# A change to a kernel

A Trainium2 kernel in raw Bass. Each change is traced through the code before it is run; then its result is given, and at the end why.

## The inputs

The reference program's inputs, by name, type and shape:

~~~text
x: float32 [6250, 256]
src: int32 [100000]
dst: int32 [100000]
L0_gnn_weight: float32 [256, 256]
L0_gnn_attn_l: float32 [4, 64]
L0_gnn_attn_r: float32 [4, 64]
L0_ffn_router_w: float32 [8, 256]
L0_ffn_w1: float32 [8, 256, 256]
L0_ffn_b1: float32 [8, 256]
L0_ffn_w2: float32 [8, 256, 256]
L0_ffn_b2: float32 [8, 256]
~~~

## The kernel

This version passes the check below. Parts that the changes do not touch are left out, as marked.

~~~python
import itertools
import concourse.bass as bass
from concourse import mybir
from contextlib import ExitStack
N, D, H, C, E = 6250, 256, 4, 64, 8
P = 128
KT = D // P
TILES = -(-N // P)
GT = 7
GROUPS = TILES // GT
LAST = N - (P - 1) * TILES
TAIL = N - (TILES - 1) * P
EPS = 1e-5
SLOPE = 0.01
SPLIT = 64.0
UNSPLIT = 1.0 / (SPLIT * SPLIT)
H_SPLIT = 8.0
H_UNSPLIT = 1.0 / (H_SPLIT * SPLIT)
# ... lines 19 to 22 left out
RING = 2 * GT
# ... lines 24 to 26 left out
EXT = D + 2 * H
EARLY = 3
XT_RING = 3
PACE = 5
HEAD_PIECES = 2
VARS = 2 * GT + GT
XPAIRS = -(-GT // 2)
assert HEAD_PIECES + 2 * GROUPS == PIECES
EDGES = 100000
assert P * TILES <= EDGES
assert TILES == GROUPS * GT and 0 < LAST < TILES and TAIL <= P
# ... lines 38 to 51 left out
NP = len(PAIRS)
# ... lines 53 to 60 left out
X2_RING = 4
SCATTER_LAG = 7
PACK = 4
WORDS = -(-TILES // PACK)
EXTRA_WORDS = -(-EXTRAS // PACK)
# ... lines 66 to 71 stand in the diff
    ALU = mybir.AluOpType
    ACT = mybir.ActivationFunctionType
    X = mybir.AxisListType.X
    ENG = mybir.EngineType
    table = nc.dram_tensor("token_table", (P * TILES, ROW), fp32, kind="Internal").ap()
    ctx = ExitStack()
    with ctx:
        def sb(name, shape, dt=fp32):
            return ctx.enter_context(nc.sbuf_tensor(name, shape, dt))
        def sem(name):
            return ctx.enter_context(nc.semaphore(name))
        def sems(name, n):
            return [sem(f"{name}{i}") for i in range(n)]
        bank = [ctx.enter_context(nc.psum_tensor(f"bank{i}", [P, 512], fp32)) for i in range(8)]
        ident = sb("ident", [P, P])
        before = sb("before", [P, P])
        before16 = sb("before16", [P, P], fp16)
        ones16 = sb("ones16", [P, P], fp16)
# ... lines 90 to 104 left out
        eights = sb("eights", [P, P], fp16)
# ... lines 106 to 120 left out
        b2_in = sb("b2_in", [64, E, D])
        b2_hi = sb("b2_hi", [64, E, D], fp16)
        b2_parts = sb("b2_parts", [P, E, D], fp16)
        w_hi = [sb(f"w{n}_hi", [P, E, KT, D], fp16) for n in (1, 2)]
        w_lo = [sb(f"w{n}_lo", [P, E, KT, D], fp16) for n in (1, 2)]
# ... lines 126 to 141 left out
        hot = work[:, 0:n_hot].bitcast(fp16).rearrange("p (t n) -> p t n", t=TILES)
        at = n_hot
        tile_val = work[:, at:at + n_val].bitcast(fp16).rearrange("p (t n q) -> p t n q", t=TILES, n=2)
        at += n_val
        tile_hot = work[:, at:at + n_val // 2 + 1].bitcast(fp16)[:, 0:n_val].rearrange("p (t q) -> p t q", t=TILES)
        at += n_val // 2 + 1
        picked = work[:, at:at + TILES * NP].rearrange("p (t n) -> p t n", t=TILES)
# ... lines 149 to 152 left out
        x2T = work[:, at:at + X2_RING * D].bitcast(fp16).rearrange("p (r h d) -> p r h d", r=X2_RING, h=2)
# ... lines 154 to 179 left out
        gap = sb("gap", [P, GT])
        gap_exp = sb("gap_exp", [P, GT])
        gap_sum = sb("gap_sum", [P, GT])
        share = sb("share", [P, 2, GT])
# ... lines 184 to 191 stand in the diff
        totals = sb("totals", [NP, P])
        start_row = sb("start_row", [P, NP])
        start_col = sb("start_col", [NP, 1])
        place = sb("place", [P, TILES])
# ... lines 196 to 213 left out
        h_hi = sb("h_hi", [P, RINGS, D], fp16)
        h_lo = sb("h_lo", [P, RINGS, D], fp16)
        s_const = sem("constants_made")
# ... lines 217 to 220 left out
        s_small = sem("small_inputs_loaded")
# ... lines 222 to 232 left out
        s_b2_hi = sem("second_biases_hi")
# ... lines 234 to 240 left out
        s_xT = sem("edge_tile_in_sbuf")
        s_proj = sem("edge_tile_projected")
        s_xta = sem("projection_in_sbuf")
# ... lines 244 to 249 left out
        s_logit = sem("logits_done")
        s_scaled = sem("logits_scaled")
        s_gap = sem("logit_gap")
        s_gapexp = sem("logit_gap_exp")
# ... lines 254 to 260 stand in the diff
        v_r = sem("vector_route_chain")
        v_s = sem("vector_stats_chain")
        s_total = sem("totals_done")
        s_totals_sb = sem("totals_in_sbuf")
        s_start = sem("starts_done")
# ... lines 266 to 304 left out
            def ready(self):
                at_least(self.eng, self.s, self.n)
            def __call__(self, ins):
                self.n += 1
                return ins.then_inc(self.s, 1)
        def x_rows(ap, g):
            return ap[0:(P - 1) * TILES, :].rearrange("(p t) d -> p t d", t=TILES)[:, g * GT:(g + 1) * GT, :]
# ... lines 312 to 317 stand in the diff
            return range(HEAD_PIECES + 2 * g, HEAD_PIECES + 2 * g + 2)
        def piece(n):
            return n % 2, n // 2
        def load_edges(eng, n, edge):
# ... lines 322 to 337 left out
        def _(sp):
# ... lines 339 to 359 left out
            for n in pieces_of(0):
# ... lines 361 to 365 left out
            for g in range(GROUPS):
                if g + 1 < GROUPS:
# ... lines 368 to 370 left out
                if g + 1 < GROUPS:
                    for n in pieces_of(g + 1):
                        load_piece(n)
            store(GROUPS - 1)
# ... lines 375 to 377 left out
        def _(pool):
            nc.gpsimd.memset(ident[:], 1.0).then_inc(s_const, 1)
            nc.gpsimd.memset(before[:], 1.0).then_inc(s_const, 1)
            nc.gpsimd.memset(spare[:], 1.0).then_inc(s_const, 1)
            nc.gpsimd.memset(b2_parts[:], 0.0).then_inc(s_const, 1)
            nc.gpsimd.memset(eights[:], 0.0).then_inc(s_const, 1)
            nc.gpsimd.memset(ones16[:], 1.0).then_inc(s_const, 1)
            pool.wait_ge(s_const, 1)
            nc.gpsimd.affine_select(out=ident[:], in_=ident[:], compare_op=ALU.is_equal, fill=0.0, base=0,
                                    pattern=[[-1, P]], channel_multiplier=1).then_inc(s_const, 1)
# ... lines 388 to 397 left out
            for t in range(GT):
                gather(t)
                if t == 0:
                    pool.wait_ge(s_const, 2)
                    nc.gpsimd.affine_select(out=before[:], in_=before[:], compare_op=ALU.is_gt, fill=0.0, base=0,
                                            pattern=[[1, P]], channel_multiplier=-1).then_inc(s_const, 1)
                if t == 1:
                    nc.gpsimd.iota(token[:], pattern=[[1, TILES]], base=0, channel_multiplier=TILES,
                                   allow_small_or_imprecise_dtypes=True).then_inc(s_const, 1)
            for t in range(GT, GT + EARLY):
                gather(t)
            for g in range(GROUPS):
                for t in range((g + 1) * GT + EARLY, min((g + 2) * GT + EARLY, TILES)):
                    gather(t)
                if g == 0:
                    nc.gpsimd.iota(iota[:], pattern=[[1, P]], base=0, channel_multiplier=0,
                                   allow_small_or_imprecise_dtypes=True).then_inc(s_const, 1)
                    nc.gpsimd.iota(iota_p[:], pattern=[[1, 1]], base=0, channel_multiplier=1,
                                   allow_small_or_imprecise_dtypes=True).then_inc(s_const, 1)
                    nc.gpsimd.iota(iota_tile[:], pattern=[[P, TILES]], base=0, channel_multiplier=0,
                                   allow_small_or_imprecise_dtypes=True).then_inc(s_const, 1)
# ... lines 419 to 435 left out
            pool.wait_ge(s_store[0], 16 * ((GROUPS + 1) // 2))
            pool.wait_ge(s_store[1], 16 * (GROUPS // 2))
# ... lines 438 to 445 left out
        def _(act):
# ... lines 447 to 450 left out
            act.dma_start(router_in[:], router_w).then_inc(s_small, 16)
            act.dma_start(b1_in[:], b1.rearrange("e (h f) -> (e h) f", h=KT)).then_inc(s_small, 16)
            for part in (0, 32):
                act.dma_start(b2_in[part:part + 1, :, :], b2.rearrange("(o e) d -> o e d", o=1)).then_inc(s_small, 16)
            def piece_hi(n):
                which, e = piece(n)
                act.wait_ge(s_stage[n % STAGE], 16 * (n // STAGE + 1))
                nc.scalar.activation(w_hi[which][:, e, :, :].rearrange("p k n -> p (k n)"), stage[:, n % STAGE, :],
                                     ACT.Copy, scale=SPLIT).then_inc(s_piece_hi, 1)
            def edge_to_sbuf(t):
                act.wait_ge(s_tr, t + 1)
                nc.scalar.copy(xT[:, t % XT_RING, :, :, :].rearrange("p n k c -> p (n k c)"), bank[t % 2][:]).then_inc(s_xT, 1)
            def projection_to_sbuf(t):
# ... lines 464 to 467 left out
                nc.scalar.copy(xta[:, g % 2, t % GT, :], bank[2 + t % 2][:, 0:EXT]).then_inc(s_xta, 1)
            def edge_exp(g):
                act.wait_ge(s_shift, g + 1)
                nc.scalar.activation(expo[:], shifted[:], ACT.Exp).then_inc(s_exp, 1)
# ... lines 472 to 475 left out
                nc.scalar.copy(x1T[:, begin:end, :, :].rearrange("p t k c -> p (t k c)"),
                               bank[4 + (g * XPAIRS + n) % 2][:, 0:(end - begin) * D]).then_inc(s_x1sb, 1)
            def roots(g):
                act.wait_ge(s_var, g + 1)
# ... lines 480 to 485 stand in the diff
            ring_end = RING * 2 * D
            x_end = ring_end + 2 * GT * D
            def clear(begin, end):
                nc.scalar.activation(flat_acc[:, begin:end].rearrange("p (n c) -> p n c", c=P),
                                     ident[:].unsqueeze(1).to_broadcast([P, (end - begin) // P, P]), ACT.Copy, scale=0.0).then_inc(s_zero, 1)
            act.wait_ge(s_mid, 1)
            for k in range(KT):
                last = nc.scalar.copy(w_ext[:, k, 0:D], bank[4 + k][:, 0:D])
            last.then_inc(s_mid_sb, 1)
            for n in range(HEAD_PIECES):
                piece_hi(n)
            act.wait_ge(s_const, 3)
# ... lines 498 to 503 left out
                    projection_to_sbuf(t - 1)
            projection_to_sbuf(GT - 1)
            for g in range(GROUPS):
                more = g + 1 < GROUPS
# ... lines 508 to 550 stand in the diff
            for g in range(GROUPS):
                act.wait_ge(s_tiled, g + 1)
                nc.scalar.activation(tile_val[:, g * GT:(g + 1) * GT, 0, :], tile_hot[:, g * GT:(g + 1) * GT, :], ACT.Copy,
                                     scale=iota_p[:, 0:1]).then_inc(s_val_p, 1)
                if g in ON_ACT:
                    for t in range(g * GT, (g + 1) * GT):
                        last = nc.scalar.activation(tile_val[:, t, 1, :], tile_hot[:, t, :], ACT.Copy, scale=float(t))
                    last.then_inc(s_val_act, 1)
            act.wait_ge(s_order, 1)
            nc.scalar.copy(order_t[:], bank[1][0:2 * TILES, 0:P]).then_inc(s_order_t, 1)
            def sorted_normal(k):
                act.wait_ge(s_rows[k % ROWS_RING], 16 * (k // ROWS_RING + 1))
                row = rows[:, k % ROWS_RING, :]
                nc.scalar.activation(x2[:, k % X2_RING, :], row[:, 0:D], ACT.Identity,
                                     bias=row[:, SHIFT:SHIFT + 1], scale=row[:, RSTD:RSTD + 1]).then_inc(s_x2, 1)
            def sorted_hi(k):
                act.wait_ge(s_back, k + 1)
                nc.scalar.activation(x2T[:, k % X2_RING, 0, :], bank[6 + k % 2][:, 0:D], ACT.Copy, scale=SPLIT).then_inc(s_sx_hi, 1)
            def hidden(i, bias_of):
# ... lines 570 to 572 left out
                for f in range(KT):
                    last = nc.scalar.activation(h32[:, i % RINGS, f * P:(f + 1) * P], bank[i % RINGS][:, f * P:(f + 1) * P], ACT.Gelu,
                                                bias=bias_of(f), scale=UNSPLIT)
                last.then_inc(s_gelu, 1)
            def hidden_hi(i):
                act.wait_ge(s_gelu, i + 1)
                nc.scalar.activation(h_hi[:, i % RINGS, :], h32[:, i % RINGS, :], ACT.Copy, scale=H_SPLIT).then_inc(s_hhi, 1)
            experts = {}
            def load_experts():
                _, words = nc.values_load_multi_w_load_instructions(
# ... lines 583 to 611 left out
        def _(dve):
            setup = Chain(dve, v_setup)
            nc.vector.memset(centre_off[:], -1.0 / D)
            dve.wait_ge(s_const, 7)
            nc.vector.tensor_scalar(centre[:], ident[:], -1.0 / D, None, ALU.add).then_inc(s_centre, 1)
# ... lines 617 to 625 left out
                nc.vector.memset(steps_uv[0:1, n:n + 1], float(PAIRS[n][0] - a + E * (PAIRS[n][1] - b)))
            for n in range(PACK):
                nc.vector.memset(six_bits[:, :, n], float(64 ** n))
            nc.vector.memset(expert_parts[:], 0.0)
            nc.vector.memset(extra_parts[:], 0.0)
# ... lines 631 to 638 stand in the diff
            dve.sem_inc(s_memsets, 1)
            def piece_lo(n):
                which, e = piece(n)
                dve.wait_ge(s_piece_hi, n + 1)
                nc.vector.scalar_tensor_tensor(out=w_lo[which][:, e, :, :].rearrange("p k n -> p (k n)"), in0=stage[:, n % STAGE, :],
                                               scalar=SPLIT, in1=w_hi[which][:, e, :, :].rearrange("p k n -> p (k n)"),
                                               op0=ALU.mult, op1=ALU.subtract).then_inc(s_piece_lo, 1)
            edge, route, stat = Chain(dve, v_e), Chain(dve, v_r), Chain(dve, v_s)
            wide = [P, GT, E]
            powers = power2[:].unsqueeze(1).to_broadcast(wide)
            def attention_columns():
                dve.wait_ge(s_attn, 32)
                dve.wait_ge(s_mid_sb, 1)
                for n, to in enumerate((w_ext[:, :, D:D + H], w_left[:])):
                    setup.ready()
                    setup(nc.vector.tensor_tensor(attn_prod[:], w_ext[:, :, 0:D].rearrange("p k (h c) -> p k h c", h=H),
                                                  attn[:, n, :, :].unsqueeze(1).to_broadcast([P, KT, H, C]), ALU.mult))
                    setup.ready()
                    setup(nc.vector.tensor_reduce(to, attn_prod[:], X, ALU.add))
                setup.ready()
# ... lines 659 to 667 left out
            def second_biases():
                dve.wait_ge(s_b2_hi, 1)
                setup(nc.vector.scalar_tensor_tensor(out=b2_parts[32:33, :, :].rearrange("p e d -> p (e d)"),
                                                     in0=b2_in[32:33, :, :].rearrange("p e d -> p (e d)"), scalar=SPLIT,
                                                     in1=b2_hi[32:33, :, :].rearrange("p e d -> p (e d)"),
                                                     op0=ALU.mult, op1=ALU.subtract))
            def early_constants():
                dve.wait_ge(s_const, 9)
                setup(nc.vector.tensor_scalar(valid[:], token[:], float(N), None, ALU.is_lt))
                setup(nc.vector.tensor_copy(before16[:], before[:]))
                setup.ready()
                setup(nc.vector.tensor_scalar(shift_out[:], valid[:], 8192.0, -8192.0, ALU.mult, ALU.add))
                dve.sem_inc(s_memsets, 1)
            def pick_constants():
                dve.wait_ge(s_const, 12)
                both = slice(0, 2 * TILES)
                setup(nc.vector.tensor_scalar(part_of[:], iota_p[both, :], float(TILES), None, ALU.is_ge))
                setup.ready()
                setup(nc.vector.scalar_tensor_tensor(out=tile_row[:], in0=part_of[:], scalar=-float(TILES), in1=iota_p[both, :],
                                                     op0=ALU.mult, op1=ALU.add))
                setup(nc.vector.tensor_scalar(tile_step[:], part_of[:], 1.0 - TILES, float(TILES), ALU.mult, ALU.add))
                setup.ready()
                setup(nc.vector.tensor_scalar(pick[:, 0:TILES], iota[both, 0:TILES], tile_row[:, 0:1], tile_step[:, 0:1],
                                              ALU.is_equal, ALU.mult))
            def edge_stats(t):
                dve.wait_ge(s_gather[t % RING], 32 * (t // RING + 1))
                nc.vector.bn_stats(stats[:, t % GT, :], xds[:, t % RING, 0, :])
                nc.vector.bn_stats(stats[:, GT + t % GT, :], xds[:, t % RING, 1, :]).then_inc(s_stat, 1)
            def variances(first, last, tiles):
# ... lines 697 to 708 left out
                nc.vector.tensor_tensor(var[:, these], spread[:, these], apart[:, these], ALU.add).then_inc(s_var, 1)
            def step(g):
                now, past, more = g < GROUPS, g > 0, g + 1 < GROUPS
                b, q = g % 2, 1 - g % 2
                first, last = 0 if now else 2 * GT, VARS
                nxt = (g + 1) * GT
                mine = pair_hot[:, (g - 1) * GT:g * GT, :]
                dve.wait_ge(s_root, g + 1)
                edge(nc.vector.reciprocal(base[:, first:last], root[:, first:last]))
                edge.ready()
                edge(nc.vector.scalar_tensor_tensor(out=newton[:, first:last], in0=base[:, first:last], scalar=-0.5,
                                                    in1=base[:, first:last], op0=ALU.mult, op1=ALU.mult))
                if more:
                    edge_stats(nxt)
                edge.ready()
                edge(nc.vector.tensor_tensor(newton[:, first:last], newton[:, first:last], var[:, first:last], ALU.mult))
                if past:
                    dve.wait_ge(s_logit, g)
                edge.ready()
                edge(nc.vector.scalar_tensor_tensor(out=rstd[:, first:last], in0=newton[:, first:last], scalar=1.5,
                                                    in1=base[:, first:last], op0=ALU.add, op1=ALU.mult))
                if now:
                    dve.wait_ge(s_xta, nxt)
                edge.ready()
                if now:
                    edge(nc.vector.tensor_tensor(scaled[:], xta[:, b, :, D:EXT].rearrange("p t (n h) -> p t n h", n=2),
                                                 rstd[:, 0:2 * GT].rearrange("p (n t) -> p t n", n=2).unsqueeze(3).to_broadcast([P, GT, 2, H]),
                                                 ALU.mult))
                if past:
                    nc.vector.tensor_tensor(logit[:], logit_bank(g - 1), rstd[:, 2 * GT:VARS].unsqueeze(2).to_broadcast(wide),
                                            ALU.mult).then_inc(s_scaled, 1)
                    nc.vector.tensor_copy(row_out[:, q, :, RSTD], rstd[:, 2 * GT:VARS])
                if now:
                    edge.ready()
                    edge(nc.vector.tensor_tensor(score[:], scaled[:, :, 0, :], scaled[:, :, 1, :], ALU.add))
                if past:
                    dve.wait_ge(s_scaled, g)
                    route(nc.vector.tensor_reduce(best[:, 0, :], logit[:], X, ALU.max))
                    nc.vector.scalar_tensor_tensor(out=row_out[:, q, :, SHIFT], in0=mean2[:], scalar=-0.5,
                                                   in1=rstd[:, 2 * GT:VARS], op0=ALU.mult, op1=ALU.mult)
                if now:
# ... lines 750 to 752 left out
                if past:
                    route.ready()
                    route(nc.vector.tensor_tensor(hit[:], logit[:], best[:, 0, :].unsqueeze(2).to_broadcast(wide), ALU.is_equal))
                if now:
                    edge.ready()
                    edge(nc.vector.tensor_reduce(top[:], lrelu[:], X, ALU.max))
                if past:
                    route.ready()
                    route(nc.vector.tensor_tensor(hit[:], hit[:], powers, ALU.mult))
                if now:
                    edge.ready()
                    nc.vector.tensor_tensor(shifted[:], lrelu[:], top[:].unsqueeze(2).to_broadcast([P, GT, H]),
                                            ALU.subtract).then_inc(s_shift, 1)
                if past:
                    route.ready()
# ... lines 768 to 775 stand in the diff
                                                         in0=chosen[:, 0, :, :].rearrange("p t e -> p (t e)"), scalar=LOW,
                                                         in1=logit[:].rearrange("p t e -> p (t e)"), op0=ALU.mult, op1=ALU.add))
                if now:
                    dve.wait_ge(s_exp, g + 1)
                    edge(nc.vector.tensor_reduce(total[:], expo[:], X, ALU.add))
                if past:
                    route.ready()
                    route(nc.vector.tensor_reduce(best[:, 1, :], rest[:], X, ALU.max))
                if now:
                    edge.ready()
                    edge(nc.vector.reciprocal(total[:], total[:]))
                if past:
                    route.ready()
                    nc.vector.tensor_tensor(gap[:], best[:, 1, :], best[:, 0, :], ALU.subtract).then_inc(s_gap, 1)
                    route(nc.vector.tensor_tensor(hit[:], rest[:], best[:, 1, :].unsqueeze(2).to_broadcast(wide), ALU.is_equal))
                if now:
                    edge.ready()
                    edge(nc.vector.tensor_tensor(total[:], total[:], rstd[:, 0:GT], ALU.mult))
                if past:
                    route.ready()
                    route(nc.vector.tensor_tensor(hit[:], hit[:], powers, ALU.mult))
                if now:
                    edge.ready()
                    edge(nc.vector.tensor_tensor(alpha[:], expo[:], total[:].unsqueeze(2).to_broadcast([P, GT, H]), ALU.mult))
                if past:
                    route.ready()
                    route(nc.vector.tensor_reduce(key[:, 1, :], hit[:], X, ALU.max))
                if now:
# ... lines 804 to 809 stand in the diff
                    nc.vector.tensor_tensor(chosen[:, 1, :, :], powers, key[:, 1, :].unsqueeze(2).to_broadcast(wide), ALU.is_equal)
                    if g * GT > LAST:
                        route.ready()
                        route(nc.vector.tensor_tensor(code[:], code[:], valid[:, (g - 1) * GT:g * GT], ALU.mult))
                    route.ready()
                    nc.vector.tensor_tensor(mine, pair_code[:].unsqueeze(1).to_broadcast([P, GT, NP]),
                                            code[:].unsqueeze(2).to_broadcast([P, GT, NP]), ALU.is_equal).then_inc(s_hot, 1)
# ... lines 817 to 831 stand in the diff
                    edge.ready()
                    nc.vector.tensor_tensor(row_out[:, b, :, 0:D].rearrange("p t (h c) -> p t h c", h=H),
                                            xres[:, b, :, :].rearrange("p t (h c) -> p t h c", h=H),
                                            message[:].unsqueeze(2).to_broadcast([P, GT, H, C]), ALU.add).then_inc(s_x1, 1)
                if more:
                    for t in range(2, 5):
                        edge_stats(nxt + t)
                if now:
# ... lines 840 to 843 left out
                if more:
                    edge_stats(nxt + 5)
                if more:
                    edge_stats(nxt + 6)
                if now:
# ... lines 849 to 855 stand in the diff
                    dve.wait_ge(s_rank, g)
                    nc.vector.tensor_tensor(ranked[:], rank_bank, mine, ALU.mult).then_inc(s_ranked, 1)
                    route.ready()
                    route(nc.vector.reciprocal(gap_sum[:], gap_sum[:]))
                    dve.wait_ge(s_ranked, g)
                    nc.vector.tensor_reduce(rank[:, (g - 1) * GT:g * GT], ranked[:], X, ALU.add)
                    route.ready()
                    nc.vector.tensor_scalar(share[:, 0, :], gap_sum[:], H_UNSPLIT, None, ALU.mult)
                    route(nc.vector.scalar_tensor_tensor(out=share[:, 1, :], in0=gap_exp[:], scalar=H_UNSPLIT, in1=gap_sum[:],
                                                         op0=ALU.mult, op1=ALU.mult))
                    route.ready()
                    for n in range(2):
                        ins = nc.vector.tensor_tensor(weighted[:, n, :, :], chosen[:, n, :, :],
                                                      share[:, n, :].unsqueeze(2).to_broadcast(wide), ALU.mult)
                    route(ins)
                    route.ready()
                    nc.vector.tensor_tensor(row_out[:, q, :, COMB:COMB + E], weighted[:, 0, :, :], weighted[:, 1, :, :],
                                            ALU.add).then_inc(s_comb, 1)
            attention_columns()
            edge_stats(0)
            for n in range(HEAD_PIECES):
                piece_lo(n)
            edge_stats(1)
            small_inputs()
            for t in range(2, GT):
                edge_stats(t)
                if t == 3:
                    router_columns()
            variances(0, 2 * GT, GT)
            early_constants()
            for g in range(GROUPS + 1):
# ... lines 887 to 905 stand in the diff
            order_chain(nc.vector.tensor_reduce(place[:], picked[:], X, ALU.add))
            cuts.ready()
            cuts(nc.vector.tensor_scalar(cut_tile[:], cut_tile[:], ROUND, None, ALU.add))
            order_chain.ready()
            order_chain(nc.vector.tensor_tensor(place[:], place[:], rank[:], ALU.add))
            cuts.ready()
            cuts(nc.vector.tensor_scalar(cut_tile[:], cut_tile[:], ROUND, None, ALU.subtract))
            order_chain.ready()
            order_chain(nc.vector.tensor_scalar(tile_of[:], place[:], 1.0 / P, 127.0 / 256.0, ALU.mult, ALU.subtract))
            cuts.ready()
            nc.vector.tensor_scalar(cut_begun[:], cut_tile[0:NP, :], float(P), start_col[:, 0:1], ALU.mult, ALU.is_ge).then_inc(s_cut, 1)
            order_chain.ready()
            order_chain(nc.vector.tensor_scalar(tile_of[:], tile_of[:], ROUND, None, ALU.add))
            cuts(nc.vector.scalar_tensor_tensor(out=cut_lane[:], in0=cut_tile[:], scalar=-float(P), in1=start_row[0:2 * TILES, :],
                                                op0=ALU.mult, op1=ALU.add))
            order_chain.ready()
            order_chain(nc.vector.tensor_scalar(tile_of[:], tile_of[:], ROUND, None, ALU.subtract))
            order_chain.ready()
            order_chain(nc.vector.scalar_tensor_tensor(out=lane_of[:], in0=tile_of[:], scalar=-float(P), in1=place[:],
                                                       op0=ALU.mult, op1=ALU.add))
            def mark_tiles(g):
                sl = slice(g * GT, (g + 1) * GT)
                nc.vector.tensor_tensor(tile_hot[:, sl, :], iota[:, 0:TILES].unsqueeze(1).to_broadcast([P, GT, TILES]),
                                        tile_of[:, sl].unsqueeze(2).to_broadcast([P, GT, TILES]), ALU.is_equal).then_inc(s_tiled, 1)
# ... lines 930 to 932 left out
            order_chain.ready()
            mark_tiles(0)
            for g in range(GROUPS):
                sl = slice(g * GT, (g + 1) * GT)
                if g + 1 < GROUPS:
                    mark_tiles(g + 1)
                if g not in ON_ACT:
                    dve.wait_ge(s_tiled, g + 1)
                    nc.vector.tensor_tensor(tile_val[:, sl, 1, :], tile_hot[:, sl, :],
                                            iota[:, sl].unsqueeze(2).to_broadcast([P, GT, TILES]), ALU.mult).then_inc(s_val_t, 1)
                nc.vector.tensor_tensor(hot[:, sl, :], iota[:].unsqueeze(1).to_broadcast([P, GT, P]),
                                        lane_of[:, sl].unsqueeze(2).to_broadcast([P, GT, P]), ALU.is_equal).then_inc(s_hotted, 1)
                cuts.ready()
                if g == 0:
                    dve.wait_ge(s_cut_n, 1)
                    cuts(nc.vector.tensor_tensor(cut_new[:], bank[3][0:2 * TILES, 0:NP], seen[:], ALU.is_gt))
                if g == 1:
                    cuts(nc.vector.scalar_tensor_tensor(out=cut_new[:], in0=cut_lane[:], scalar=0.0, in1=cut_new[:],
                                                        op0=ALU.is_gt, op1=ALU.mult))
                if g == 2:
                    cuts(nc.vector.scalar_tensor_tensor(out=cut_new[:], in0=cut_tile[:], scalar=-float(DUMMY), in1=cut_new[:],
                                                        op0=ALU.add, op1=ALU.mult))
                if g == 3:
                    cuts(nc.vector.tensor_scalar(cut_new[:], cut_new[:], float(DUMMY), None, ALU.add))
                if g == 0:
                    dve.wait_ge(s_parts, 1)
                    cuts(nc.vector.tensor_reduce(expert_sums[:], expert_parts[:], X, ALU.add))
                if g == 1:
                    nc.vector.tensor_copy(expert_of[:], expert_sums[:]).then_inc(s_uv_sb, 1)
                if g == 4:
                    cuts(nc.vector.tensor_tensor(extra_parts[:].rearrange("p w n -> p (w n)")[:, 0:EXTRAS], cut_new[0:1, 1:NP],
# ... lines 964 to 976 left out
            def load_experts():
                _, words = nc.values_load_multi_w_load_instructions(
# ... lines 979 to 985 left out
            def load_tiles():
                _, words = nc.values_load_multi_w_load_instructions(
# ... lines 988 to 991 left out
            def extra_normal(k):
                dve.wait_ge(s_rows[k % ROWS_RING], 16 * (k // ROWS_RING + 1))
                row = rows[:, k % ROWS_RING, :]
                nc.vector.tensor_scalar(x2[:, k % X2_RING, :], row[:, 0:D], row[:, RSTD:RSTD + 1], row[:, SHIFT:SHIFT + 1],
                                        ALU.mult, ALU.add).then_inc(s_x2_new, 1)
# ... lines 997 to 1059 left out
        def _(pe):
            pe.wait_ge(s_centre, 1)
            pe.wait_ge(s_w_raw, 16)
            for k in range(KT):
                for m in range(KT):
                    last = nc.tensor.matmul(bank[4 + k][:, 0:D], (centre if k == m else centre_off)[:], w_raw[:, m, :],
                                            start=(m == 0), stop=(m == KT - 1))
            last.then_inc(s_mid, 1)
            def edge_transpose(t):
                pe.wait_ge(s_gather[t % RING], 32 * (t // RING + 1))
                for n in range(2):
                    for k in range(KT):
                        last = nc.tensor.transpose(bank[t % 2][:, (n * KT + k) * P:(n * KT + k + 1) * P],
                                                   xds[:, t % RING, n, k * P:(k + 1) * P], ident[:])
                last.then_inc(s_tr, 1)
            def project(t):
                pe.wait_ge(s_xT, t + 1)
                at_least(pe, s_xta, t - 1)
# ... lines 1078 to 1080 left out
                for k in range(KT):
                    last = nc.tensor.matmul(bank[2 + t % 2][:, D + H:EXT], xT[:, t % XT_RING, 1, k, :], w_left[:, k, :],
                                            start=(k == 0), stop=(k == KT - 1))
                last.then_inc(s_proj, 1)
            def x1_transpose(g, n, begin, end):
# ... lines 1086 to 1089 left out
                for t in range(begin, end):
                    for k in range(KT):
                        last = nc.tensor.transpose(bank[4 + (g * XPAIRS + n) % 2][:, ((t - begin) * KT + k) * P:((t - begin) * KT + k + 1) * P],
                                                   row_out[:, g % 2, t, k * P:(k + 1) * P], ident[:])
                last.then_inc(s_x1tr, 1)
            def router(g, n, begin, end):
# ... lines 1096 to 1098 left out
                for t in range(begin, end):
                    for k in range(KT):
                        last = nc.tensor.matmul(logit_bank(g)[:, t, :], x1T[:, t, k, :], router_t[:, k, :],
                                                start=(k == 0), stop=(k == KT - 1))
                if end == GT:
                    last.then_inc(s_logit, 1)
            def count_pairs(g):
                pe.wait_ge(s_hot, g + 1)
                at_least(pe, s_ranked, g)
# ... lines 1108 to 1119 stand in the diff
                for k in range(KT):
                    nc.tensor.transpose(bank[6][:, k * E:(k + 1) * E], router_in[:, k * P:(k + 1) * P], ident[0:E, 0:E])
                nc.tensor.transpose(bank[6][:, 16:16 + E * KT], b1_in[:], ident[0:E * KT, 0:E * KT])
                last = nc.tensor.matmul(bank[6][0:NP, 32:33], steps_uv[:], one[:], start=True, stop=True)
                last.then_inc(s_turned, 1)
            def centre_router():
                pe.wait_ge(s_router_in, 1)
                for k in range(KT):
                    for m in range(KT):
                        last = nc.tensor.matmul(bank[7][:, k * E:(k + 1) * E], (centre if k == m else centre_off)[:], router_raw[:, m, :],
                                                start=(m == 0), stop=(m == KT - 1))
                last.then_inc(s_router, 1)
# ... lines 1132 to 1144 left out
            for g in range(GROUPS):
                more = g + 1 < GROUPS
                nxt = (g + 1) * GT
                if more:
                    edge_transpose(nxt)
# ... lines 1150 to 1157 stand in the diff
                        edge_transpose(nxt + GT - 1)
                if more:
                    project(nxt + GT - 2)
# ... lines 1161 to 1172 stand in the diff
            nc.tensor.matmul(bank[3][0:2 * TILES, 0:NP], ones_row[:], cut_begun[:], start=True, stop=True).then_inc(s_cut_n, 1)
            for g in range(GROUPS):
                pe.wait_ge(s_hotted, g + 1)
                if g in ON_ACT:
                    pe.wait_ge(s_val_act, sum(n <= g for n in ON_ACT))
                else:
                    pe.wait_ge(s_val_t, sum(n <= g and n not in ON_ACT for n in range(GROUPS)))
                pe.wait_ge(s_val_p, g + 1)
                for t in range(g * GT, (g + 1) * GT):
                    last = nc.tensor.matmul(bank[1][0:2 * TILES, 0:P], tile_val[:, t, :, :].rearrange("p n q -> p (n q)"), hot[:, t, :],
                                            start=(t == 0), stop=(t == TILES - 1))
            last.then_inc(s_order, 1)
# ... lines 1185 to 1190 stand in the diff
                else:
                    pe.wait_ge(s_x2, k - EXTRAS + 1)
                for c in range(KT):
                    last = nc.tensor.transpose(bank[6 + k % 2][:, c * P:(c + 1) * P], x2[:, k % X2_RING, c * P:(c + 1) * P], ident[:])
                last.then_inc(s_back, 1)
# ... lines 1196 to 1207 left out
            def second_bias(i):
                k, n = ITEMS[i]
                if n is None:
                    return b2_parts[:, NEW[k + 1], :]
                return b2_parts[:, bass.ds(experts[k - EXTRAS][n], 1), :].rearrange("p e n -> p (e n)")
# ... lines 1213 to 1216 left out
            def first(i, j):
                r = ITEMS[i][0] % X2_RING
                for f in range(KT):
                    parts = [(lo, half, c) for c in range(KT) for lo, half in ((0, 0), (0, 1), (1, 0))]
                    for m, (lo, half, c) in enumerate(parts):
                        last = nc.tensor.matmul(bank[i % RINGS][:, f * P:(f + 1) * P], first_weights(i, lo, c, f),
# ... lines 1223 to 1226 left out
                last.then_inc(s_h, 1)
            def second(i, j):
# ... lines 1229 to 1232 left out
                for m, (h, lo, c) in enumerate(parts):
# ... lines 1234 to 1236 left out
                    last = nc.tensor.matmul(y, h[:, i % RINGS, c * P:(c + 1) * P], second_weights(i, lo, c),
                                            start=False, stop=(m == len(parts) - 1))
                last.then_inc(s_y, 1)
            experts = {}
            def load_experts():
                _, words = nc.values_load_multi_w_load_instructions(
# ... lines 1243 to 1293 left out
~~~

## The check

Each version is built for the chip and then run in the instruction-level simulator with its race detector on. The run must end, and the outputs must be finite and agree with the reference within bounds. A version can fail by a data race, a semaphore race, a deadlock, NaN or inf, wrong values, a read of memory that it has not written, or a refusal by the build. The simulator fills memory that was never written with NaN and refuses most reads of bytes that still belong to an earlier tile.

## Change 1, to the kernel above

~~~diff
--- before.py
+++ after.py
@@ -66,6 +66,7 @@
 LAG = 2
 ON_ACT = (0, 1, 3, 4)
 RINGS = 3
+WARM = (10, 9, 12, 8, 14)
 def build(nc, x, src, dst, weight, attn_l, attn_r, router_w, w1, b1, w2, b2, out):
     fp32, fp16 = mybir.dt.float32, mybir.dt.float16
     i32, u32 = mybir.dt.int32, mybir.dt.uint32
@@ -184,8 +185,6 @@
         weighted = sb("weighted", [P, 2, GT, E])
         code = sb("code", [P, GT])
         pair_hot = sb("pair_hot", [P, TILES, NP], fp16)
-        group_sum = sb("group_sum", [P, NP])
-        running = sb("running", [P, GROUPS + 1, NP], fp16)
         ranked = sb("ranked", [P, GT, NP])
         rank = sb("rank", [P, TILES])
         spare_out = sb("spare_out", [P, 1])
@@ -254,7 +253,6 @@
         s_comb = sem("combine_ready")
         s_store = sems("rows_stored", 2)
         s_hot = sem("pairs_marked")
-        s_running = sem("pairs_counted")
         s_rank = sem("ranks_done")
         s_ranked = sem("ranks_read")
         v_e = sem("vector_edge_chain")
@@ -312,6 +310,7 @@
         def logit_bank(g):
             return bank[6][:, (g % 2) * 64:(g % 2) * 64 + GT * E].rearrange("p (t e) -> p t e", e=E)
         rank_bank = bank[7][:, 0:GT * NP].rearrange("p (t n) -> p t n", n=NP)
+        starts = bank[1][:, 0:GROUPS * NP].rearrange("p (g n) -> p g n", n=NP)
         def pairs_of_tiles():
             return [(b, min(b + 2, GT)) for b in range(0, GT, 2)]
         def pieces_of(g):
@@ -480,6 +479,13 @@
                 only = slice(2 * GT, VARS) if g == GROUPS else slice(0, VARS)
                 nc.scalar.activation(root[:, only], var[:, only], ACT.Sqrt).then_inc(s_root, 1)
                 nc.scalar.activation(spare[:, 1:2], spare[:, 0:1], ACT.Exp)
+            def second_biases():
+                act.wait_ge(s_small, 16 * 4)
+                act.wait_ge(s_const, 4)
+                nc.scalar.activation(b2_hi[32:33, :, :].rearrange("p e d -> p (e d)"), b2_in[32:33, :, :].rearrange("p e d -> p (e d)"),
+                                     ACT.Copy, scale=SPLIT).then_inc(s_b2_hi, 1)
+                nc.scalar.activation(b2_parts[0:1, :, :].rearrange("p e d -> p (e d)"), b2_in[0:1, :, :].rearrange("p e d -> p (e d)"),
+                                     ACT.Copy, scale=SPLIT)
             def gap_to_exp(g):
                 act.wait_ge(s_gap, g + 1)
                 nc.scalar.activation(gap_exp[:], gap[:], ACT.Exp).then_inc(s_gapexp, 1)
@@ -508,43 +514,44 @@
                 nxt = (g + 1) * GT
                 if more:
                     edge_to_sbuf(nxt)
+                if g == 0:
+                    edge_exp(g)
+                    second_biases()
+                if more:
                     edge_to_sbuf(nxt + 1)
                     projection_to_sbuf(nxt)
-                edge_exp(g)
+                else:
+                    for n in pieces_of(g):
+                        piece_hi(n)
+                if g > 0:
+                    edge_exp(g)
                 if more:
                     edge_to_sbuf(nxt + 2)
                     projection_to_sbuf(nxt + 1)
                 if g > 0:
                     gap_to_exp(g - 1)
                 nc.scalar.activation(spare[:, 1:2], spare[:, 0:1], ACT.Sqrt)
-                if g == GROUPS - 1:
-                    act.wait_ge(s_small, 16 * 4)
-                    act.wait_ge(s_const, 4)
-                    nc.scalar.activation(b2_parts[0:1, :, :].rearrange("p e d -> p (e d)"), b2_in[0:1, :, :].rearrange("p e d -> p (e d)"),
-                                         ACT.Copy, scale=SPLIT)
-                    nc.scalar.activation(b2_hi[32:33, :, :].rearrange("p e d -> p (e d)"), b2_in[32:33, :, :].rearrange("p e d -> p (e d)"),
-                                         ACT.Copy, scale=SPLIT).then_inc(s_b2_hi, 1)
                 if more:
                     for t in range(3, GT - 1):
                         edge_to_sbuf(nxt + t)
                         projection_to_sbuf(nxt + t - 1)
-                for n in pieces_of(g):
-                    piece_hi(n)
-                if not more:
+                if more:
+                    for n in pieces_of(g):
+                        piece_hi(n)
+                else:
                     act.wait_ge(s_stat, TILES)
-                    for n in range(2):
-                        clear(n * ring_end // 2, (n + 1) * ring_end // 2)
+                    clear(0, ring_end // 2)
                 for n, (begin, end) in enumerate(pairs_of_tiles()):
                     x1_to_sbuf(g, n, begin, end)
                     if n == 1 and more:
                         edge_to_sbuf(nxt + GT - 1)
-                if not more:
-                    clear(ring_end, x_end)
                 roots(g + 1)
                 if more:
                     projection_to_sbuf(nxt + GT - 2)
                     projection_to_sbuf(nxt + GT - 1)
+            clear(ring_end // 2, ring_end)
             gap_to_exp(GROUPS - 1)
+            clear(ring_end, x_end)
             act.wait_ge(s_comb, GROUPS)
             clear(x_end, (TILES + 1) * D)
             nc.scalar.activation(spare_out[:], iota_p[:, 0:1], ACT.Gelu)
@@ -631,8 +638,6 @@
             nc.vector.memset(seen[:, 0:1], float(NP))
             for j in range(1, NP):
                 nc.vector.memset(seen[:, j:j + 1], float(SEEN[j - 1] + 1))
-            setup(nc.vector.memset(running[:, 0, :], 0.0))
-            setup.ready()
             for part in (0, 32):
                 setup(nc.vector.memset(eights[part:part + 1, :], H_SPLIT))
             setup.ready()
@@ -768,8 +773,11 @@
                     route(nc.vector.tensor_reduce(key[:, 0, :], hit[:], X, ALU.max))
                     route.ready()
                     route(nc.vector.tensor_tensor(chosen[:, 0, :, :], powers, key[:, 0, :].unsqueeze(2).to_broadcast(wide), ALU.is_equal))
-                if more:
+                if more and past:
                     edge_stats(nxt + 1)
+                if not more and now:
+                    for n in pieces_of(g):
+                        piece_lo(n)
                 if past:
                     route.ready()
                     route(nc.vector.scalar_tensor_tensor(out=rest[:].rearrange("p t e -> p (t e)"),
@@ -804,6 +812,9 @@
                     edge.ready()
                     nc.vector.tensor_tensor(prod[:], xta[:, b, :, 0:D].rearrange("p t (h c) -> p t h c", h=H),
                                             alpha[:].unsqueeze(3).to_broadcast([P, GT, H, C]), ALU.mult).then_inc(s_prod, 1)
+                if not past:
+                    second_biases()
+                    edge_stats(nxt + 1)
                 if past:
                     route.ready()
                     route(nc.vector.tensor_tensor(code[:], key[:, 0, :], key[:, 1, :], ALU.add))
@@ -817,15 +828,9 @@
                 if now:
                     dve.wait_ge(s_prod, g + 1)
                     edge(nc.vector.tensor_tensor(half_sum[:], prod[:, :, 0:2, :], prod[:, :, 2:4, :], ALU.add))
-                if past:
-                    dve.wait_ge(s_hot, g)
-                    route(nc.vector.tensor_reduce(group_sum[:], mine.rearrange("p t n -> p n t"), X, ALU.add))
                 if now:
                     edge.ready()
                     edge(nc.vector.tensor_tensor(message[:], half_sum[:, :, 0, :], half_sum[:, :, 1, :], ALU.add))
-                if past:
-                    route.ready()
-                    nc.vector.tensor_tensor(running[:, g, :], running[:, g - 1, :], group_sum[:], ALU.add).then_inc(s_running, 1)
                 if now:
                     dve.wait_ge(s_x[b], x_count(g))
                     at_least(dve, s_store[b], 16 * (g // 2))
@@ -849,7 +854,7 @@
                     variances(0 if more else 2 * GT, VARS, min(nxt + GT, TILES))
                 if past and not now:
                     dve.wait_ge(s_total, 1)
-                    nc.vector.tensor_copy(totals[:], bank[4][0:NP, 0:P]).then_inc(s_totals_sb, 1)
+                    nc.vector.tensor_copy(totals[:], bank[0][0:NP, 0:P]).then_inc(s_totals_sb, 1)
                 if past:
                     dve.wait_ge(s_gapexp, g)
                     route(nc.vector.tensor_scalar(gap_sum[:], gap_exp[:], 1.0, None, ALU.add))
@@ -887,19 +892,19 @@
                 step(g)
                 if g == 1:
                     pick_constants()
-                if g < GROUPS:
+                if g < GROUPS - 1:
                     for n in pieces_of(g):
                         piece_lo(n)
-                if g == GROUPS - 1:
-                    second_biases()
             setup.ready()
             order_chain, cuts = Chain(dve, v_o), Chain(dve, v_c)
             order_chain(nc.vector.tensor_tensor(rank[:], rank[:], shift_out[:], ALU.add))
             dve.wait_ge(s_start, 1)
-            order_chain(nc.vector.tensor_copy(start_row[:], bank[5][:, 0:NP]))
-            order_chain(nc.vector.tensor_copy(start_col[:], bank[5][0:NP, 32:33]))
-            order_chain.ready()
-            order_chain(nc.vector.tensor_tensor(picked[:], pair_hot[:], start_row[:].unsqueeze(1).to_broadcast([P, TILES, NP]), ALU.mult))
+            order_chain(nc.vector.tensor_tensor(picked[:].rearrange("p (g t) n -> p g t n", g=GROUPS),
+                                                pair_hot[:].rearrange("p (g t) n -> p g t n", g=GROUPS),
+                                                starts.unsqueeze(2).to_broadcast([P, GROUPS, GT, NP]), ALU.mult))
+            cuts(nc.vector.tensor_copy(start_row[:], starts[:, 0, :]))
+            cuts(nc.vector.tensor_copy(start_col[:], bank[5][0:NP, 0:1]))
+            cuts.ready()
             cuts(nc.vector.tensor_scalar(cut_tile[:], start_row[0:2 * TILES, :], 1.0 / P, 127.0 / 256.0, ALU.mult, ALU.subtract))
             nc.vector.tensor_scalar(begun[:], iota_tile[0:NP, :], start_col[:, 0:1], None, ALU.is_ge).then_inc(s_begun, 1)
             order_chain.ready()
@@ -1108,12 +1113,23 @@
                 mine = pair_hot[:, g * GT:(g + 1) * GT, :]
                 nc.tensor.matmul(rank_bank.rearrange("p t n -> p (t n)"), before16[:], mine.rearrange("p t n -> p (t n)"),
                                  start=True, stop=False)
-                nc.tensor.matmul(rank_bank, ones16[:], running[:, g, :].unsqueeze(1).to_broadcast([P, GT, NP]), start=False, stop=False)
                 for t in range(GT - 1):
                     last = nc.tensor.matmul(rank_bank[:, t + 1:GT, :], ones16[:],
                                             pair_hot[:, g * GT + t, :].unsqueeze(1).to_broadcast([P, GT - 1 - t, NP]),
                                             start=False, stop=(t == GT - 2))
                 last.then_inc(s_rank, 1)
+            def total_pairs(g):
+                for t in range(g * GT, (g + 1) * GT):
+                    last = nc.tensor.matmul(bank[0][0:NP, 0:P], pair_hot[:, t, :], ones16[:], start=(t == 0), stop=(t == TILES - 1))
+                    if g + 1 < GROUPS:
+                        nc.tensor.matmul(starts[:, g + 1:GROUPS, :], ones16[:],
+                                         pair_hot[:, t, :].unsqueeze(1).to_broadcast([P, GROUPS - 1 - g, NP]),
+                                         start=False, stop=False)
+                if g == GROUPS - 1:
+                    last.then_inc(s_total, 1)
+            def keep_clock(n):
+                for _ in range(n):
+                    nc.tensor.matmul(bank[2][:, 0:4 * P], ones16[:], ones16[:].unsqueeze(1).to_broadcast([P, 4, P]), start=True, stop=True)
             def turn_small_inputs():
                 pe.wait_ge(s_small, 16 * 4)
                 pe.wait_ge(s_memsets, 1)
@@ -1150,8 +1166,19 @@
                     for t in range(1, GT - 1):
                         edge_transpose(nxt + t)
                         project(nxt + t - 1)
+                else:
+                    pe.wait_ge(s_xT, TILES)
+                    pe.wait_ge(s_xta, TILES)
+                    pe.wait_ge(s_hot, GROUPS - 2)
+                    nc.tensor.matmul(starts, ones16[:], before16[:, 0:1].unsqueeze(1).to_broadcast([P, GROUPS, NP]), start=True, stop=False)
+                    for n in range(GROUPS - 2):
+                        total_pairs(n)
+                    keep_clock(WARM[0])
                 if g > 0:
                     count_pairs(g - 1)
+                if not more:
+                    total_pairs(GROUPS - 2)
+                    keep_clock(WARM[1])
                 for n, (begin, end) in enumerate(pairs_of_tiles()):
                     x1_transpose(g, n, begin, end)
                     if n == 1 and more:
@@ -1161,12 +1188,14 @@
                     project(nxt + GT - 1)
                 for n, (begin, end) in enumerate(pairs_of_tiles()):
                     router(g, n, begin, end)
-            pe.wait_ge(s_running, GROUPS)
-            nc.tensor.matmul(bank[4][0:NP, 0:P], running[:, GROUPS, :], ones16[:], start=True, stop=True).then_inc(s_total, 1)
+            keep_clock(WARM[2])
+            pe.wait_ge(s_hot, GROUPS)
+            total_pairs(GROUPS - 1)
             count_pairs(GROUPS - 1)
             pe.wait_ge(s_totals_sb, 1)
-            nc.tensor.matmul(bank[5][:, 0:NP], totals[:], before[0:NP, 0:NP], start=True, stop=True)
-            nc.tensor.matmul(bank[5][0:NP, 32:33], before[0:NP, 0:NP], totals[:, 0:1], start=True, stop=True).then_inc(s_start, 1)
+            nc.tensor.matmul(starts, totals[:], before[0:NP, 0:NP].unsqueeze(1).to_broadcast([NP, GROUPS, NP]), start=False, stop=True)
+            nc.tensor.matmul(bank[5][0:NP, 0:1], before[0:NP, 0:NP], totals[:, 0:1], start=True, stop=True).then_inc(s_start, 1)
+            keep_clock(WARM[3])
             pe.wait_ge(s_begun, 1)
             nc.tensor.matmul(bank[6][0:1, 0:TILES], col_uv[:], begun[:], start=True, stop=True).then_inc(s_uv, 1)
             pe.wait_ge(s_cut, 1)
@@ -1185,6 +1214,7 @@
             pe.wait_ge(s_order_t, 1)
             pe.wait_ge(s_pick, 1)
             nc.tensor.matmul(bank[4][:, 0:PICKS], order_t[:], pick[:], start=True, stop=True).then_inc(s_picked, 1)
+            keep_clock(WARM[4])
             def sorted_transpose(k):
                 if k < EXTRAS:
                     pe.wait_ge(s_x2_new, k + 1)
~~~

### Trace

**Step 1. The hunks in order.**
- `WARM` holds five counts for filler matmuls.
- `group_sum`, `running` and `s_running` are removed.
- `starts` is a new view of `bank[1][:, 0:GROUPS*NP]`.
- ACT: `second_biases` moves to g == 0 and its two activations swap. `edge_exp(0)`, the last `piece_hi` pair and the `clear` calls move.
- DVE setup: the memset of `running` and one `setup.ready()` go.
- DVE `step`: the last `piece_lo` pair moves inside, `second_biases` goes to g == 0, `edge_stats(nxt + 1)` moves for g == 0, and the group sums go.
- DVE end: `totals` comes from bank 0, `picked` reads `starts` from PSUM, and `start_col` reads column 0 of bank 5.
- PE: `count_pairs` loses the `running` term. `total_pairs` (banks 0 and 1) and `keep_clock` (bank 2) are new, and the final matmuls change.

**Step 2. Arithmetic of the new counting.** TILES = 49, GT = 7, GROUPS = 7. The line defining `NP` is printed but `PAIRS` is not; pairs of 8 experts suggest 28, which makes `starts` 196 columns, under 512. `before` keeps 1 where column > partition, so `before16[:, 0:1]` is all zeros. The first matmul with `start=True` therefore writes 0 over all of `starts` and sets its bits. `total_pairs(0)` adds the pair counts of tiles 0..6 to groups 1..6. `total_pairs(3)` adds to 4..6, `total_pairs(5)` to 6, and `total_pairs(6)` adds to none. The final matmul adds, for each group, the sum of totals of lower pairs. `rank` lacks the earlier groups' counts and `starts[:, g, :]` supplies exactly those. `starts[:, 0, :]` is the pure pair start, as `start_row` needs. Padding has zero `pair_hot` and keeps -8192 from `shift_out`. The values agree.

**Step 3. Do the accumulation bits survive?** Bank 0's group opens at t == 0 and closes at t == 48, and bank 1's opens before it. The Trainium skill's PSUM page says a first matmul clears bits over its own bank and quadrants only. Between opening and closing, later starts go to bank 2 (`keep_clock`), bank 7 (`rank_bank`), banks 4/5 (transposes) and bank 6 (router). None touches 0 or 1, since edge transposes ended with tile 48 in g == 5. Both sums stay intact.

**Step 4. Readers of banks 0, 1 and 2 before the new writes.** ACT reads banks 0/1 in `edge_to_sbuf` and 2/3 in `projection_to_sbuf`. PE waits `s_xT` >= 49 and `s_xta` >= 49 first. ACT reaches both at the end of its g = 5 trip, needing PE work of g = 5, `s_var` from DVE step 5 and SP's loads of pieces 12 and 13. The waits both order the banks and resolve.

**Step 5. `pair_hot` before each read.** `s_hot` >= 5 covers groups 0..4; it is reached in DVE step 5. `total_pairs(5)` follows `count_pairs(5)`, which waits `s_hot` >= 6. `total_pairs(6)` follows `pe.wait_ge(s_hot, GROUPS)`. `ones16` and `before16` are ordered through DVE: it waited `s_const` >= 7 and made `before16` before any `s_hot`. DVE lost its own `s_hot` wait before `ranked` reads `mine`; `dve.wait_ge(s_rank, g)` replaces it, since PE's rank matmuls waited for that `s_hot`.

**Step 6. End handshake.** DVE step 7 raises `s_hot` to 7. PE runs `total_pairs(6)` and raises `s_total`, then `count_pairs(6)` with `s_ranked` >= 6 already met. DVE copies bank 0 and raises `s_totals_sb`. PE writes `starts`, then bank 5, with `s_start` on the second; matmuls complete in program order, so both have landed. Bank 5's last x1 tile was copied out by ACT before the router could read it (router's wait lines are not printed, but `x1T` is its operand). No cycle appears.

**Step 7. DVE reads of `starts`.** `picked` has shapes [128, 7, 7, NP], three free dims, with one PSUM input. `message` broadcasts use the same rank. `start_row` and `start_col` are followed by `cuts.ready()` before `cut_tile` and `begun`; `picked` is followed by `order_chain.ready()` before the reduce. Could the order matmul overwrite bank 1 too soon? It waits for `s_hotted` >= 1, raised after both chains were waited on. The PE work in between goes to banks 2, 6 and 3.

**Step 8. `keep_clock`.** Output is 512 fp32 in bank 2, exactly one bank; the moving operand is [128, 4, 128] fp16, also 512. The output is 2-D and the operand 3-D. The Trainium skill does not say whether a builder compares ranks; element counts match. Nothing reads bank 2 until the expert phase, where PE itself rewrites it in order. The layout of the left-out expert lines cannot be checked.

**Step 9. Second biases at g = 0.** ACT waits `s_small` >= 64, the full 4 × 16, and `s_const` >= 4, the `b2_parts` memset. `s_b2_hi` now no longer covers the row 0 write. DVE writes only row 32, so it does not need row 0. PE reads row 0 much later, after many ACT increments that follow that write in ACT's strict FIFO. DVE waits for `s_b2_hi` after `s_prod`; ACT gets there after `edge_to_sbuf(7)` and `edge_exp(0)`, whose `s_shift` DVE already raised. This resolves.

**Step 10. Last pieces.** Pieces 14 and 15: ACT does `piece_hi` at the start of g = 6 without needing DVE step 6. SP issues their loads in its g = 5 trip, before `store(GROUPS - 1)`. The slot release needs at most pieces 12 and 13, done by DVE after step 5. DVE in step 6 then waits `s_piece_hi` >= 16. Order of pieces stays 0..15 on both engines. `edge_stats` still runs 7, 8, 9 at g = 0.

**Step 11. Clears and the removed ready.** Ranges are 0..3584, 3584..7168, 7168..10752, then the rest: still four `s_zero` increments in the same order. Each starts no earlier than before, relative to its readers: `s_stat` >= 49 for the ring, the last x1 copy for `x_end`. The removed `setup.ready()` is followed by another before `dve.sem_inc(s_memsets, 1)`, so the sequencer increment still comes after the `eights` memsets. That memset follows the Pool one through `s_const` >= 7.

**Step 12. Weighing.** No fault was found. The riskiest new access is `starts` in bank 1, shared with edge transposes before and the order matmul after; `pe.wait_ge(s_xT, TILES)` and `pe.wait_ge(s_hotted, g + 1)` close it. Remaining doubt lies in the rank mismatch of `keep_clock` and in left-out lines. The forecast is a pass.

Verdict before the run: it passes the check (chance of passing: 88 in 100).

### Result

The version passed the check. It also gave the right result on a Trainium2 chip.

## Why change 1 passed

A near version failed with a data race:

~~~text
PsumBankConflict: PSUM bank conflict (core 0): PE WRITE(bank2) and the earlier Activation READ(bank2) both use PSUM bank 2, partitions 0-31, and nothing orders them: the earlier instruction is Activation instruction #180 and engine PE is only synchronized with Activation instructions through #176.
Prior Instruction I-1441 : ACT TensorCopy wait:S[edge_tile_projected]>=49 out=[dt.float32@work_set+3120:[[9072, 128], [1, 264]]] in=[dt.float32@bank2_set:[[512, 128], [1, 264]]]  update:S[projection_in_sbuf]++1
[cut]
~~~

From that version to this one:

~~~diff
--- before.py
+++ after.py
@@ -1125,5 +1125,5 @@
                         nc.tensor.matmul(starts[:, g + 1:GROUPS, :], ones16[:],
                                          pair_hot[:, t, :].unsqueeze(1).to_broadcast([P, GROUPS - 1 - g, NP]),
-                                         start=(t == 0), stop=False)
+                                         start=False, stop=False)
                 if g == GROUPS - 1:
                     last.then_inc(s_total, 1)
@@ -1169,5 +1169,7 @@
                 else:
                     pe.wait_ge(s_xT, TILES)
+                    pe.wait_ge(s_xta, TILES)
                     pe.wait_ge(s_hot, GROUPS - 2)
+                    nc.tensor.matmul(starts, ones16[:], before16[:, 0:1].unsqueeze(1).to_broadcast([P, GROUPS, NP]), start=True, stop=False)
                     for n in range(GROUPS - 2):
                         total_pairs(n)
@@ -1177,5 +1179,4 @@
                 if not more:
                     total_pairs(GROUPS - 2)
-                    pe.wait_ge(s_xta, TILES)
                     keep_clock(WARM[1])
                 for n, (begin, end) in enumerate(pairs_of_tiles()):
@@ -1193,7 +1194,5 @@
             count_pairs(GROUPS - 1)
             pe.wait_ge(s_totals_sb, 1)
-            nc.tensor.matmul(starts[:, 0, :], totals[:], before[0:NP, 0:NP], start=True, stop=True)
-            nc.tensor.matmul(starts[:, 1:GROUPS, :], totals[:], before[0:NP, 0:NP].unsqueeze(1).to_broadcast([NP, GROUPS - 1, NP]),
-                             start=False, stop=True)
+            nc.tensor.matmul(starts, totals[:], before[0:NP, 0:NP].unsqueeze(1).to_broadcast([NP, GROUPS, NP]), start=False, stop=True)
             nc.tensor.matmul(bank[5][0:NP, 0:1], before[0:NP, 0:NP], totals[:, 0:1], start=True, stop=True).then_inc(s_start, 1)
             keep_clock(WARM[3])
~~~

The place most easily broken is the first filler burst in the last PE trip. `keep_clock(WARM[0])` writes `bank[2][:, 0:4 * P]`, and ACT's last projection copies still read banks 2 and 3. Tile 48 lands in bank 2 + 48 % 2 = bank 2. `projection_to_sbuf(48)` raises `s_xta` to 49, so `pe.wait_ge(s_xta, TILES)`, placed before the burst, waits for exactly that read. `pe.wait_ge(s_xT, TILES)` does not cover it, because ACT copies the edge tile earlier than the projection.

The near version had the first `s_xT` wait but held the `s_xta` wait back until after `total_pairs(GROUPS - 2)`, just before `keep_clock(WARM[1])`. The message names a PE write of bank 2 against ACT `I-1441`, which waited for `edge_tile_projected >= 49` and reads `bank2_set`. PE was synchronized only through ACT #176, and the read is #180. The PE instruction is cut from the message; it is likely the first matmul of `keep_clock(WARM[0])`.

The rule is the checker's, in the message: two engines on one PSUM bank and the same partitions must be ordered. The Trainium skill's PSUM page says the same of the chip, by bank and quadrant. The near version was not run on a chip as far as is printed.

The trace in hindsight. The forecast was right. Step 4 decided it: it joined banks 2/3 to `s_xta` >= 49 before the new writes, which is the order the near version lacked. Step 12 named `starts` in bank 1 as the riskiest access, while the printed failure was in bank 2. Step 2 took NP = 28 from an unprinted `PAIRS`. Step 6 left out the router's wait lines, and step 10's slot release rested on a `STAGE` that is not printed. The pass settles, for this build, step 8's doubt about a 2-D output with a 3-D moving operand, and it shows no fault from the left-out lines in this run.

To carry over. When filler or moved matmuls write a PSUM bank that another engine still drains, check that the wait on that bank's last read stands before the first such write; a wait on a different copy by the same engine may stop short of it.
